# A change to a kernel

A Trainium2 kernel in raw Bass. Each change is traced through the code before it is run; then its result is given, and at the end why.

## The inputs

From the reference program:

~~~python
kernel_name = 'mk_recurrent_d2_jaxref_r8_09d4a2'
~~~

The reference program's inputs, by name, type and shape:

~~~text
L0_attn_x: float32 [1, 1024, 256]
L0_attn_wq: float32 [256, 16, 128]
L0_attn_wk: float32 [256, 16, 128]
L0_attn_wv: float32 [256, 16, 128]
L0_attn_wo: float32 [16, 128, 256]
L0_attn_q_scale: float32 [128]
L0_attn_k_scale: float32 [128]
L0_ffn_router_w: float32 [32, 256]
L0_ffn_e_bias: float32 [32]
L0_ffn_W_gate: float32 [32, 256, 128]
L0_ffn_W_up: float32 [32, 256, 128]
L0_ffn_W_down: float32 [32, 128, 256]
L0_ffn_shared_gate: float32 [256, 256]
L0_ffn_shared_up: float32 [256, 256]
L0_ffn_shared_down: float32 [256, 256]
L1_attn_Wq: float32 [256, 128]
L1_attn_Wk: float32 [256, 128]
L1_attn_Wkg1: float32 [256, 16]
L1_attn_Wkg2: float32 [16, 128]
L1_attn_bkg2: float32 [128]
L1_attn_Wv: float32 [256, 256]
L1_attn_Wg: float32 [256, 256]
L1_attn_bg: float32 [256]
L1_attn_Wo: float32 [256, 256]
L1_attn_ln1_w: float32 [256]
L1_attn_ln2_w: float32 [256]
L1_attn_W1: float32 [256, 704]
L1_attn_W3: float32 [256, 704]
L1_attn_W2: float32 [704, 256]
L1_ffn_router_w: float32 [256, 64]
L1_ffn_router_bias: float32 [64]
L1_ffn_wg: float32 [64, 256, 64]
L1_ffn_wu: float32 [64, 256, 64]
L1_ffn_wd: float32 [64, 64, 256]
L1_ffn_swg: float32 [2, 256, 256]
L1_ffn_swu: float32 [2, 256, 256]
L1_ffn_swd: float32 [2, 256, 256]
~~~

## The kernel

This version passes the check below. Parts that the changes do not touch are left out, as marked.

~~~python
import concourse.bass as bass
import numpy as np
from concourse import mybir
from contextlib import ExitStack
F32 = mybir.dt.float32
F16 = mybir.dt.float16
ALU = mybir.AluOpType
ACT = mybir.ActivationFunctionType
AX = mybir.AxisListType
P = 128
T = 1024
NT = T // P
D = 256
# ... lines 14 to 16 left out
H, HD = 16, 128
# ... lines 18 to 87 left out
def layer_norm(nc, env, tag, x, xn, xnT):
    sem, ident, psum = env["sem"], env["ident"], env["psum"]
    with ExitStack() as local:
# ... lines 91 to 94 left out
        inv = local.enter_context(nc.sbuf_tensor(tag + "_inv", [P, NT], F32))
        stats_done, mv_done, var_ready, std_ready = (sem(tag + s) for s in ("_st", "_mv", "_var", "_std"))
        inv_done, xn_ready, xT_ready, evac_done = (sem(tag + s) for s in ("_inv", "_xn", "_xT", "_ev"))
        with nc.Block() as block:
# ... lines 99 to 116 left out
            def _(act):
                act.wait_ge(var_ready, 1)
                act.activation(std[:, :], var[:, :], ACT.Sqrt).then_inc(std_ready, 1)
                for n in range(NT):
                    act.wait_ge(xT_ready, n + 1)
                    act.activation(xnT[:, :, n * P:(n + 1) * P],
                                   psum[:, n % 2, 0:D].rearrange("p (c t) -> p c t", c=DC),
                                   ACT.Copy).then_inc(evac_done, 1)
# ... lines 125 to 152 left out
def route0(nc, env, router_w, e_bias):
# ... lines 154 to 156 left out
    with ExitStack() as local:
# ... lines 158 to 174 left out
        with nc.Block() as block:
# ... lines 176 to 198 left out
            def _(act):
                act.wait_ge(rwT_ready, 1)
                act.activation(rwT[:, :, :], turned, ACT.Copy).then_inc(rwT_done, 1)
# ... lines 202 to 240 left out
def experts0(nc, env, w_gate, w_up, w_down):
# ... lines 242 to 246 left out
    with ExitStack() as local:
# ... lines 248 to 253 left out
        with nc.Block() as block:
            @block.tensor
            def _(pe):
                for c in range(DC):
                    for k, (at, size) in enumerate(cuts):
                        bank = c * len(cuts) + k
                        for n in range(NT):
                            slots = member[:, n, :, :].rearrange("p e c -> p (e c)")[:, at:at + size]
                            pe.matmul(psum[:, bank, 0:size], xn_h[:, n, c * P:(c + 1) * P], slots,
                                      start=(n == 0), stop=False)
                            last = pe.matmul(psum[:, bank, 0:size], xn_l[:, n, c * P:(c + 1) * P], slots,
# ... lines 265 to 273 left out
            def _(act):
                for c in range(DC):
                    for k, (at, size) in enumerate(cuts):
                        bank = c * len(cuts) + k
                        act.wait_ge(gathered, bank + 1)
                        act.activation(xgT[:, c, at:at + size], psum[:, bank, 0:size], ACT.Copy).then_inc(xg_done, 1)
# ... lines 280 to 345 left out
def combine0(nc, env, shared_gate, shared_up, shared_down):
# ... lines 347 to 350 left out
    with ExitStack() as local:
# ... lines 352 to 359 left out
        with nc.Block() as block:
# ... lines 361 to 365 left out
            def _(pe):
# ... lines 367 to 374 left out
                for step in range(2 * IC):
                    t, ic = step // IC, step % IC
                    bank = 4 + 2 * (step % 2)
                    if step >= 2:
                        pe.wait_ge(h_ready, step - 1)
                    for j in range(2):
                        for c in range(DC):
                            last = pe.matmul(psum[:, bank + j, :], w3T[j][:, c, ic * P:(ic + 1) * P],
# ... lines 383 to 385 left out
            def _(act):
                for i in range(3):
                    act.wait_ge(wT_ready, i + 1)
                    act.activation(w3T[i][:, :, :], psum[:, i, :].rearrange("p (c x) -> p c x", c=2),
                                   ACT.Copy).then_inc(wT_done, 1)
# ... lines 391 to 410 left out
                for s in range(ST):
                    if s >= 2:
                        pe.wait_ge(yl_done, s - 1)
                    for c in range(DC):
                        last = pe.transpose(psum[:, s % 2, c * P:(c + 1) * P], yT[:, c, s * P:(s + 1) * P], ident[:, :])
                    last.then_inc(y_ready, 1)
                for n in range(NT):
                    slots = member[:, n, :, :].rearrange("p e c -> p (e c)")
                    for k, (at, size) in enumerate(mcuts):
                        step = 2 * n + k
                        if step >= 2:
                            pe.wait_ge(m_done, step - 1)
                        for s in range(at, at + size):
                            out = psum[:, 2 + k, :].bitcast(F16)[:, (s - at) * P:(s - at + 1) * P]
                            last = pe.transpose(out, slots[:, s * P:(s + 1) * P], ident16[:, :])
                        last.then_inc(m_ready, 1)
                    pe.wait_ge(m_done, 2 * n + 2)
                    if n == 0:
                        pe.wait_ge(yl_done, ST)
                    if n >= 2:
                        pe.wait_ge(o_done, n - 1)
                    out = psum[:, 4 + n % 2, 0:D]
                    for s in range(ST):
                        pe.matmul(out, turned[n % 2][:, s, :], yw_h[:, s, :], start=(s == 0), stop=False)
                        pe.matmul(out, turned[n % 2][:, s, :], yw_l[:, s, :], start=False, stop=False)
                    for ic in range(IC):
                        last = pe.matmul(out, hT[:, ic, n * P:(n + 1) * P], w3T[2][:, ic, :],
                                         start=False, stop=(ic == IC - 1))
                    last.then_inc(o_ready, 1)
            @block.scalar
            def _(act):
                for n in range(NT):
                    for k, (at, size) in enumerate(mcuts):
                        act.wait_ge(m_ready, 2 * n + k + 1)
                        if n >= 2:
                            act.wait_ge(o_ready, n - 1)
                        act.copy(turned[n % 2][:, at:at + size, :].rearrange("p s x -> p (s x)").bitcast(F32),
                                 psum[:, 2 + k, 0:size * P // 2]).then_inc(m_done, 1)
                for n in range(NT):
                    act.wait_ge(o_done, n + 1)
                    act.activation(gate0[:, n, :], gate0[:, n, :], ACT.Silu)
            @block.vector
            def _(dve):
                for s in range(ST):
                    dve.wait_ge(y_ready, s + 1)
                    dve.tensor_scalar(yw_h[:, s, :], psum[:, s % 2, 0:D], w_slot[:, s:s + 1], None,
                                      ALU.mult).then_inc(yh_done, 1)
                    dve.wait_ge(yh_done, s + 1)
                    dve.scalar_tensor_tensor(yw_l[:, s, :], psum[:, s % 2, 0:D], w_slot[:, s:s + 1], yw_h[:, s, :],
                                             ALU.mult, ALU.subtract).then_inc(yl_done, 1)
                for n in range(NT):
                    dve.wait_ge(o_ready, n + 1)
                    dve.tensor_copy(gate0[:, n, :], psum[:, 4 + n % 2, 0:D]).then_inc(o_done, 1)
def mixture0(nc, env, w):
    with ExitStack() as local:
        def tmp(name, shape, dt=F32):
            return local.enter_context(nc.sbuf_tensor(name, shape, dt))
        env["member"] = tmp("member", [P, NT, E0, CAP], F16)
        env["wk_h"], env["wk_l"] = tmp("wk_h", [P, NT, E0], F16), tmp("wk_l", [P, NT, E0], F16)
        env["yT"] = tmp("yT", [P, DC, SLOTS])
        env["w_slot"] = tmp("w_slot", [P, ST])
        xn_h, xn_l = tmp("xn_h", [P, NT, D], F16), tmp("xn_l", [P, NT, D], F16)
        env["xn_h"], env["xn_l"] = xn_h, xn_l
        split16(nc, env, "xn0tok", [(env["xn"][:, :, :], xn_h[:, :, :], xn_l[:, :, :])])
        route0(nc, env, w["L0_ffn_router_w"], w["L0_ffn_e_bias"])
        experts0(nc, env, w["L0_ffn_W_gate"], w["L0_ffn_W_up"], w["L0_ffn_W_down"])
        combine0(nc, env, w["L0_ffn_shared_gate"], w["L0_ffn_shared_up"], w["L0_ffn_shared_down"])
def store_tokens(nc, env, tag, out, tile):
    stored = env["sem"](tag + "_stored")
    with nc.Block() as block:
        @block.sync
        def _(sp):
            sp.dma_start(out.rearrange("(n p) d -> p n d", p=P), tile[:, :, :]).then_inc(stored, 16)
            sp.wait_ge(stored, 16)
def attention0(nc, env, w):
    sem, psum, ident, ident16 = env["sem"], env["psum"], env["ident"], env["ident16"]
    xT_h, xT_l, oT_h, oT_l = (env[k] for k in ("xT_h", "xT_l", "oT_h", "oT_l"))
    wq, wk, wv = (w["L0_attn_" + k].rearrange("(c p) h d -> p c h d", p=P) for k in ("wq", "wk", "wv"))
    SIDE = [("qk", 0), ("qk", 1), ("qk", 2), ("qk", 3), ("turn", 0), ("v", 0), ("turn", 1), ("v", 1),
            ("turn", 2), ("turn", 3)]
# ... lines 491 to 497 stand in the diff
    V_LAST = SIDE.index(("v", 1))
    LOWS = [i for i, (kind, _) in enumerate(SIDE) if kind != "qk"]
    QT = NT
    KT = NT
    PROB = 4096.0
    S_BANK, T_BANK, O_BANK, SIDE_BANK = 0, 4, 6, 7
    with ExitStack() as local:
        def tmp(name, shape, dt=F32):
            return local.enter_context(nc.sbuf_tensor("a0_" + name, shape, dt))
        wf = [tmp(f"wf{b}", [P, DC, 3, HD]) for b in range(2)]
        w_h = [tmp(f"wh{b}", [P, DC, 3, HD], F16) for b in range(2)]
        w_l = [tmp(f"wl{b}", [P, DC, 3, HD], F16) for b in range(2)]
        qk = tmp("qk", [P, NT, 2, HD])
        sq = tmp("sq", [P, NT, 2, HD])
        ss, power, rnorm = tmp("ss", [P, NT * 2]), tmp("power", [P, NT * 2]), tmp("rnorm", [P, NT * 2])
        qkT_h = [tmp(f"qkTh{b}", [P, 2, T], F16) for b in range(2)]
        qkT_l = [tmp(f"qkTl{b}", [P, 2, T], F16) for b in range(2)]
        v_h = [tmp(f"vh{b}", [P, NT, HD], F16) for b in range(2)]
        v_l = [tmp(f"vl{b}", [P, NT, HD], F16) for b in range(2)]
        lifts = tmp("lifts", [P, 2])
        scales = tmp("scales", [P, 2])
        qk_scale = tmp("qk_scale", [P, 2])
        nmax, total, tsc, rtot = (tmp(n, [P, 2]) for n in ("nmax", "total", "tsc", "rtot"))
        ex = [tmp(f"ex{b}", [P, T]) for b in range(2)]
        pr = [tmp(f"pr{b}", [P, 2, T], F16) for b in range(2)]
        pT = [tmp(f"pT{b}", [P, 2, KT, HALF], F16) for b in range(2)]
        w_loaded = [sem(f"a0_wld{b}") for b in range(2)]
        scale_loaded = [sem(f"a0_sld{b}") for b in range(2)]
        (scale_ready, w_scaled, w_high, w_ready, side_ready, side_high, side_free, sq_ready, ss_ready,
         var_ready, pow_ready, r_ready, qkn_ready, s_ready, max_ready, exp_ready, tsc_ready, rt_ready, ph_ready,
         p_ready, t_ready, pT_ready, pv_ready, o_high, o_free) = (sem("a0_" + s) for s in (
             "sc", "ws", "wh", "wr", "sr", "sh", "sf", "sq", "ss", "vr", "pw", "rr", "qn", "s", "mx", "ex",
             "ts", "rt", "ph", "p", "t", "pT", "pv", "oh", "of"))
        def heads(engine, head):
            head(0, 0, True, False)
            with engine.Fori(0, (H - 2) // 2) as i:
                for b in range(2):
                    head(2 * i + 1 + b, (1 + b) % 2, False, False)
            head(H - 1, (H - 1) % 2, False, True)
        def sides(m, part, job, t):
            for s in PLAN[m][part]:
                job(t, s)
        with nc.Block() as block:
            @block.sync
            def _(sp):
                for i, name in enumerate(("L0_attn_q_scale", "L0_attn_k_scale")):
                    sp.dma_start(scales[:, i:i + 1], w[name].rearrange("(p a) -> p a", a=1)).then_inc(scale_loaded[i], 16)
                def load(h, b):
                    for j, src in enumerate((wq, wk, wv)):
                        sp.dma_start(wf[b][:, :, j, :], src[:, :, bass.ds(h, 1), :].rearrange("p c o d -> p c (o d)"))\
                          .then_inc(w_loaded[b], 16)
                load(0, 0)
                load(1, 1)
                with sp.Fori(0, (H - 2) // 2) as i:
                    for b in range(2):
                        sp.wait_ge(w_ready, 2 * i + b + 1)
                        load(2 * i + b + 2, b)
            @block.gpsimd
            def _(pool):
                pool.memset(power[:, :], -0.5).then_inc(pow_ready, 1)
                pool.memset(lifts[:, 0:1], WSCALE).then_inc(pow_ready, 1)
                pool.memset(lifts[:, 1:2], 1.0 / WSCALE).then_inc(pow_ready, 1)
                pool.wait_ge(scale_loaded[0], 16)
                pool.wait_ge(scale_loaded[1], 16)
                pool.tensor_tensor(qk_scale[:, 0:1], scales[:, 0:1], scales[:, 1:2], ALU.mult).then_inc(scale_ready, 1)
                pool.memset(qk_scale[:, 1:2], 1.0).then_inc(scale_ready, 1)
                pool.wait_ge(pow_ready, 3)
                def split_weights(t, b, loads):
                    pool.wait_ge(w_loaded[b], 48 * loads)
                    if not isinstance(t, int) or t >= 2:
                        pool.wait_ge(side_ready, NS * (t - 2) + V_LAST + 1)
                    lift = lifts[:, 0:1].to_broadcast([P, DC * 3 * HD])
                    flat, high = (x.rearrange("p c j d -> p (c j d)") for x in (wf[b][:, :, :, :], w_h[b][:, :, :, :]))
                    pool.tensor_tensor(high, flat, lift, ALU.mult).then_inc(w_high, 1)
                    pool.wait_ge(w_high, t + 1)
                    pool.tensor_tensor(flat, flat, lift, ALU.mult).then_inc(w_scaled, 1)
                    pool.wait_ge(w_scaled, t + 1)
                    pool.tensor_tensor(w_l[b][:, :, :, :], wf[b][:, :, :, :], w_h[b][:, :, :, :],
# ... lines 576 to 582 stand in the diff
                    pool.tensor_tensor(rnorm[:, :], rnorm[:, :], lifts[:, 1:2].to_broadcast([P, NT * 2]),
                                       ALU.mult).then_inc(r_ready, 1)
                    pool.wait_ge(r_ready, 2 * t + 2)
                    flat = qk[:, :, :, :].rearrange("p n j d -> p (n j) d")
                    pool.tensor_tensor(flat, flat, bcast(rnorm[:, :], 2, HD), ALU.mult).then_inc(qkn_ready, 1)
                split_weights(0, 0, 1)
                split_weights(1, 1, 1)
                normalise(0)
                with pool.Fori(0, (H - 2) // 2) as i:
                    for b in range(2):
                        normalise(2 * i + b + 1)
                        split_weights(2 * i + b + 2, b, i + 2)
                normalise(H - 1)
            @block.tensor
            def _(pe):
                def side(t, s, b):
                    kind, g = SIDE[s]
                    if not (isinstance(t, int) and t == 0 and s == 0):
                        pe.wait_ge(side_free, NS * t + s)
                    out = psum[:, SIDE_BANK, :]
                    if kind == "turn":
                        if g == 0:
                            pe.wait_ge(qkn_ready, t + 1)
                        for k in range(4):
                            last = pe.transpose(out[:, k * P:(k + 1) * P], qk[:, 4 * (g % 2) + k, g // 2, :], ident[:, :])
                    else:
                        if s == 0:
                            pe.wait_ge(w_ready, t + 1)
                        tiles, j0, j1 = (2, 0, 2) if kind == "qk" else (4, 2, 3)
                        cols = (j1 - j0) * HD
                        for k in range(tiles):
                            n = g * tiles + k
                            dst = out[:, k * cols:(k + 1) * cols]
                            for c in range(DC):
                                xh, xl = (x[:, c, n * P:(n + 1) * P] for x in (xT_h, xT_l))
                                wh, wl = (x[b][:, c, j0:j1, :].rearrange("p j d -> p (j d)") for x in (w_h, w_l))
                                pe.matmul(dst, xh, wh, start=(c == 0), stop=False)
                                pe.matmul(dst, xh, wl, start=False, stop=False)
                                last = pe.matmul(dst, xl, wh, start=False, stop=(c == DC - 1))
                    last.then_inc(side_ready, 1)
                def scores(t, m, b):
                    if m == 0:
                        pe.wait_ge(side_free, NS * t + TURN_LAST + 1)
                    if not (isinstance(t, int) and t == 0 and m < 2):
                        pe.wait_ge(exp_ready, QT * t + m - 1)
                    qh, ql = (x[b][:, 0, m * P:(m + 1) * P] for x in (qkT_h, qkT_l))
                    bank = S_BANK + 2 * (m % 2)
                    kh, kl = ([x[b][:, 1, f * HALF:(f + 1) * HALF] for f in range(2)] for x in (qkT_h, qkT_l))
                    for f in range(2):
                        pe.matmul(psum[:, bank + f, :], qh, kh[f], start=True, stop=False)
                    for f in range(2):
                        pe.matmul(psum[:, bank + f, :], qh, kl[f], start=False, stop=False)
                    for f in range(2):
                        last = pe.matmul(psum[:, bank + f, :], ql, kh[f], start=False, stop=True)
                    last.then_inc(s_ready, 1)
                def turn(t, m):
                    pe.wait_ge(p_ready, QT * t + m + 1)
                    if not (isinstance(t, int) and t == 0 and m == 0):
                        pe.wait_ge(pT_ready, QT * t + m)
                    for part in range(2):
                        for k in range(KT):
                            out = psum[:, T_BANK + part, :].bitcast(F16)[:, k * P:(k + 1) * P]
                            last = pe.transpose(out, pr[m % 2][:, part, k * P:(k + 1) * P], ident16[:, :])
                    last.then_inc(t_ready, 1)
                def values(t, g, piece, b):
                    if piece == 0:
                        pe.wait_ge(pT_ready, QT * t + 4 * g + 4)
                        pe.wait_ge(side_free, NS * t + V_LAST + 1)
                        if not (isinstance(t, int) and t == 0 and g == 0):
                            pe.wait_ge(o_free, 2 * t + g)
                    out = psum[:, O_BANK, :]
                    for k in (2 * piece, 2 * piece + 1):
                        ph, pl = (pT[g][:, part, k, :] for part in range(2))
                        pe.matmul(out, v_h[b][:, k, :], ph, start=(k == 0), stop=False)
                        pe.matmul(out, v_h[b][:, k, :], pl, start=False, stop=False)
                        last = pe.matmul(out, v_l[b][:, k, :], ph, start=False, stop=(k == KT - 1))
                    if piece == 3:
                        last.then_inc(pv_ready, 1)
                def head(t, b, first, end):
                    nb = 1 - b
                    for m in range(QT):
                        if not end:
                            sides(m, 0, lambda u, s: side(u, s, nb), t + 1)
                        if m < QT - 1:
                            scores(t, m + 1, b)
                        elif not end:
                            scores(t + 1, 0, nb)
                        if m > 0:
                            turn(t, m - 1)
                        elif not first:
                            turn(t - 1, QT - 1)
                        if not end:
                            sides(m, 1, lambda u, s: side(u, s, nb), t + 1)
                        for g, piece in VALUES.get(m, []):
                            if g == 0:
                                values(t, g, piece, b)
                            elif not first:
                                values(t - 1, g, piece, nb)
                for s in range(NS):
                    side(0, s, 0)
                scores(0, 0, 0)
                heads(pe, head)
                turn(H - 1, QT - 1)
                for piece in range(4):
                    values(H - 1, 1, piece, (H - 1) % 2)
            @block.scalar
            def _(act):
                def side(t, s, b):
                    kind, g = SIDE[s]
                    act.wait_ge(side_ready, NS * t + s + 1)
                    bank = psum[:, SIDE_BANK, :]
                    later = not isinstance(t, int)
                    if kind == "qk":
                        if s == 0 and (later or t > 0):
                            act.wait_ge(side_ready, NS * (t - 1) + TURN_LAST + 1)
                        act.activation(qk[:, 2 * g:2 * g + 2, :, :].rearrange("p n j d -> p (n j d)"), bank,
                                               ACT.Copy).then_inc(side_free, 1)
                    elif kind == "turn":
                        j, at = g // 2, (g % 2) * HALF
                        act.activation(qkT_h[b][:, j, at:at + HALF], bank, ACT.Copy,
                                       scale=qk_scale[:, j:j + 1]).then_inc(side_high, 1)
                    else:
                        if g == 0 and (later or t >= 2):
                            act.wait_ge(pv_ready, 2 * t - 2)
                        act.activation(v_h[b][:, 4 * g:4 * g + 4, :].rearrange("p n d -> p (n d)"), bank, ACT.Copy,
                                       scale=1.0 / WSCALE).then_inc(side_high, 1)
                def exps(t, m):
                    act.wait_ge(max_ready, QT * t + m + 1)
                    if not (isinstance(t, int) and t == 0 and m < 2):
                        act.wait_ge(p_ready, QT * t + m - 1)
                    bank = S_BANK + 2 * (m % 2)
                    act.activation(ex[m % 2][:, :], psum[:, bank:bank + 2, :].rearrange("p a b -> p (a b)"), ACT.Exp,
                                   bias=nmax[:, m % 2:m % 2 + 1], accum_out=total[:, m % 2:m % 2 + 1]).then_inc(exp_ready, 1)
                def turned(t, m):
                    act.wait_ge(t_ready, QT * t + m + 1)
                    if m % 4 == 0 and (not isinstance(t, int) or t > 0):
                        act.wait_ge(pv_ready, 2 * (t - 1) + m // 4 + 1)
                    dst = pT[m // 4][:, :, :, (m % 4) * P:(m % 4 + 1) * P].bitcast(F32)
                    src = psum[:, T_BANK:T_BANK + 2, :].rearrange("p a (k q) -> p a k q", k=KT)
                    act.copy(dst, src).then_inc(pT_ready, 1)
                def outputs(t, g):
                    act.wait_ge(pv_ready, 2 * t + g + 1)
                    act.activation(oT_h[:, bass.ds(t, 1), g * HALF:(g + 1) * HALF],
                                   psum[:, O_BANK:O_BANK + 1, :], ACT.Copy, scale=1.0 / PROB).then_inc(o_high, 1)
                def head(t, b, first, end):
                    nb = 1 - b
                    for m in range(QT):
                        if not end:
                            sides(m, 0, lambda u, s: side(u, s, nb), t + 1)
                        if m > 0:
                            turned(t, m - 1)
                        elif not first:
                            turned(t - 1, QT - 1)
                        if m < QT - 1:
                            exps(t, m + 1)
                        elif not end:
                            exps(t + 1, 0)
                        if not end:
                            sides(m, 1, lambda u, s: side(u, s, nb), t + 1)
                        if not first and m == 3:
                            outputs(t - 1, 1)
                        if m == 7:
                            outputs(t, 0)
                act.wait_ge(scale_ready, 2)
                for s in range(NS):
                    side(0, s, 0)
                exps(0, 0)
                heads(act, head)
                turned(H - 1, QT - 1)
                outputs(H - 1, 1)
            @block.vector
            def _(dve):
                def side(t, s, b):
                    kind, g = SIDE[s]
                    bank = psum[:, SIDE_BANK, :]
                    if kind == "qk":
                        return
                    dve.wait_ge(side_high, len(LOWS) * t + LOWS.index(s) + 1)
                    if kind == "turn":
                        j, at = g // 2, (g % 2) * HALF
                        dve.scalar_tensor_tensor(qkT_l[b][:, j, at:at + HALF], bank, qk_scale[:, j:j + 1],
                                                 qkT_h[b][:, j, at:at + HALF], ALU.mult, ALU.subtract).then_inc(side_free, 1)
                    else:
                        four = slice(4 * g, 4 * g + 4)
                        dve.scalar_tensor_tensor(v_l[b][:, four, :].rearrange("p n d -> p (n d)"), bank, 1.0 / WSCALE,
# ... lines 768 to 774 stand in the diff
                                      ALU.add).then_inc(var_ready, 1)
                def maxima(t, m):
                    dve.wait_ge(s_ready, QT * t + m + 1)
                    if not (isinstance(t, int) and t == 0 and m < 2):
                        dve.wait_ge(exp_ready, QT * t + m - 1)
                    bank = S_BANK + 2 * (m % 2)
                    dve.tensor_reduce(nmax[:, m % 2:m % 2 + 1], psum[:, bank:bank + 2, :].rearrange("p a b -> p (a b)"),
                                      AX.X, ALU.max, negate=True).then_inc(max_ready, 1)
                def split(t, m):
                    k = m % 2
                    dve.wait_ge(exp_ready, QT * t + m + 1)
                    dve.tensor_scalar(tsc[:, k:k + 1], total[:, k:k + 1], 1.0 / PROB, None, ALU.mult).then_inc(tsc_ready, 1)
                    dve.wait_ge(tsc_ready, QT * t + m + 1)
                    dve.reciprocal(rtot[:, k:k + 1], tsc[:, k:k + 1]).then_inc(rt_ready, 1)
                    dve.wait_ge(rt_ready, QT * t + m + 1)
                    if not (isinstance(t, int) and t == 0 and m < 2):
                        dve.wait_ge(t_ready, QT * t + m - 1)
                    dve.tensor_scalar(pr[k][:, 0, :], ex[k][:, :], rtot[:, k:k + 1], None, ALU.mult).then_inc(ph_ready, 1)
                    dve.wait_ge(ph_ready, QT * t + m + 1)
                    dve.scalar_tensor_tensor(pr[k][:, 1, :], ex[k][:, :], rtot[:, k:k + 1], pr[k][:, 0, :],
                                             ALU.mult, ALU.subtract).then_inc(p_ready, 1)
                def outputs(t, g):
                    dve.wait_ge(o_high, 2 * t + g + 1)
                    at = (slice(None), bass.ds(t, 1), slice(g * HALF, (g + 1) * HALF))
                    dve.scalar_tensor_tensor(oT_l[at], psum[:, O_BANK:O_BANK + 1, :], 1.0 / PROB, oT_h[at],
                                             ALU.mult, ALU.subtract).then_inc(o_free, 1)
                def head(t, b, first, end):
                    nb = 1 - b
                    for m in range(QT):
                        if not first and m in (0, 4):
                            outputs(t - 1, m // 4)
                        if not end:
                            sides(m, 0, lambda u, s: side(u, s, nb), t + 1)
                        if not end and m == NORM_SLOT:
                            squares(t + 1)
                        if m < QT - 1:
                            maxima(t, m + 1)
                        elif not end:
                            maxima(t + 1, 0)
                        if not end:
                            sides(m, 1, lambda u, s: side(u, s, nb), t + 1)
                        split(t, m)
                for s in range(NS):
                    if s == QK_LAST + 1:
                        squares(0)
                    side(0, s, 0)
                maxima(0, 0)
                heads(dve, head)
                outputs(H - 1, 0)
                outputs(H - 1, 1)
def project0(nc, env, w):
    sem, psum = env["sem"], env["psum"]
    oT_h, oT_l, x, gate0 = (env[k] for k in ("oT_h", "oT_l", "x", "gate0"))
    with ExitStack() as local:
        def tmp(name, shape, dt=F32):
            return local.enter_context(nc.sbuf_tensor("p0_" + name, shape, dt))
        HQ = 4
        wf = [tmp(f"wf{b}", [P, HQ, D]) for b in range(2)]
        wo_h, wo_l = tmp("wo_h", [P, H, D], F16), tmp("wo_l", [P, H, D], F16)
        sg = [tmp(f"sg{b}", [P, D]) for b in range(2)]
        loaded = [sem(f"p0_ld{b}") for b in range(2)]
        wh_ready, w_ready, y_ready, sg_ready, x_ready = (sem("p0_" + s) for s in ("wh", "w", "y", "sg", "x"))
        wo = w["L0_attn_wo"].rearrange("h d e -> d h e")
        with nc.Block() as block:
            @block.sync
            def _(sp):
                for q in range(H // HQ):
                    if q >= 2:
                        sp.wait_ge(w_ready, q - 1)
                    sp.dma_start(wf[q % 2][:, :, :], wo[:, q * HQ:(q + 1) * HQ, :]).then_inc(loaded[q % 2], 16)
            @block.scalar
            def _(act):
                for q in range(H // HQ):
                    act.wait_ge(loaded[q % 2], 16 * (q // 2 + 1))
                    act.activation(wo_h[:, q * HQ:(q + 1) * HQ, :], wf[q % 2][:, :, :], ACT.Copy,
                                   scale=WSCALE).then_inc(wh_ready, 1)
            @block.vector
            def _(dve):
                for q in range(H // HQ):
                    dve.wait_ge(wh_ready, q + 1)
                    part = (slice(None), slice(q * HQ, (q + 1) * HQ))
# ... lines 856 to 877 left out
def gated_linear_attention(nc, env, w):
# ... lines 879 to 883 left out
    with ExitStack() as outer:
# ... lines 885 to 887 left out
        ms, inv, sq = keep("ms", [P, NT]), keep("inv", [P, NT]), keep("sq", [P, D])
# ... lines 889 to 891 left out
        def rms_turned(tag, source, which, xT):
            ss_done, ms_done, rt_done, inv_done, xr_ready, t_ready, evac = (
                sem(tag + s) for s in ("ss", "ms", "rt", "iv", "xr", "t", "e"))
            with ExitStack() as inner:
                xr = inner.enter_context(nc.sbuf_tensor(tag + "_xr", [P, NT, D], F32))
                with nc.Block() as block:
# ... lines 898 to 907 left out
                    def _(act):
                        for n in range(NT):
                            if n:
                                act.wait_ge(ss_done, n)
                            act.activation(sq[:, :], source[:, n, :], ACT.Square, accum_out=ms[:, n:n + 1]).then_inc(ss_done, 1)
# ... lines 913 to 915 left out
                        for n in range(NT):
                            act.wait_ge(t_ready, n + 1)
                            for c in range(DC):
                                last = act.activation(xT[:, c, n * P:(n + 1) * P], psum[:, n % 2, c * P:(c + 1) * P],
                                                      ACT.Copy, scale=ln[:, which, c:c + 1])
# ... lines 921 to 930 left out
        with ExitStack() as local:
# ... lines 932 to 965 left out
            with nc.Block() as block:
# ... lines 967 to 999 left out
                def two(bank):
                    return psum[:, bank:bank + 2, :].rearrange("p a b -> p (a b)")
                @block.scalar
                def _(act):
                    chain = Chain(act, act_done)
                    act.wait_ge(mid_ready, 1)
                    act.activation(mid[:, :], psum[0:G1, 0:2, :].rearrange("p a b -> p (a b)"), ACT.Copy).then_inc(mid_done, 1)
                    act.wait_ge(q_ready, 1)
                    act.activation(qT[:, :], two(2), ACT.Copy).then_inc(qk_done, 1)
                    act.wait_ge(q_ready, 2)
                    act.activation(kT[:, :], two(4), ACT.Copy, scale=float(GV) ** -0.5).then_inc(qk_done, 1)
                    act.wait_ge(z_ready, 1)
                    act.wait_ge(w_loaded[6], 16)
                    chain(act.activation(z[:, :], two(6), ACT.Identity, bias=bg2[:, 0:1]))
# ... lines 1014 to 1018 left out
                    for cv in range(2):
                        act.wait_ge(v_ready, cv + 1)
                        act.activation(v_h[:, cv, :], two(2 * cv), ACT.Copy).then_inc(vh_done, 1)
# ... lines 1022 to 1024 left out
                def _(dve):
                    dve.wait_ge(act_done, 4)
                    dve.scalar_tensor_tensor(z[:, :], z[:, :], 0.0, e[:, :], ALU.min, ALU.subtract).then_inc(dve_done, 1)
                    for cv in range(2):
                        dve.wait_ge(vh_done, cv + 1)
                        dve.tensor_tensor(v_l[:, cv, :], two(2 * cv), v_h[:, cv, :], ALU.subtract).then_inc(v_free, 1)
# ... lines 1031 to 1041 left out
            with nc.Block() as block:
                @block.tensor
                def _(pe):
                    def spread_values(s):
# ... lines 1046 to 1048 left out
                        for half in range(2):
                            cols = slice(half * HALF, (half + 1) * HALF)
# ... lines 1051 to 1085 left out
                def _(act):
                    for cv in range(2):
                        act.wait_ge(o_step, 8 * (cv + 1))
                        act.activation(oT[:, cv, :], psum[:, 4 + 2 * cv:6 + 2 * cv, :].rearrange("p a b -> p (a b)"),
                                       ACT.Copy).then_inc(oT_done, 1)
            t_ready, o_done = sem("g3_t"), sem("g3_o")
            with nc.Block() as block:
# ... lines 1093 to 1101 left out
                def _(act):
                    for n in range(NT):
                        act.wait_ge(t_ready, n + 1)
                        act.activation(o[:, n, :].rearrange("p (h c d) -> p c d h", c=2, d=8),
                                       psum[:, n % 2, 0:D].rearrange("p (c d h) -> p c d h", c=2, d=8), ACT.Copy).then_inc(o_done, 1)
        with ExitStack() as local:
# ... lines 1108 to 1113 left out
            wo_loaded, dve_done, sq_done, rt_done, og_ready, t_ready, evac, y_ready, s_done = (
                sem("g4_" + s) for s in ("wl", "d", "sq", "rt", "og", "t", "e", "y", "s"))
            oh = o[:, :, :].rearrange("p n (h d) -> p (n h) d", h=GH)
            with nc.Block() as block:
# ... lines 1118 to 1137 left out
                def _(act):
                    act.wait_ge(dve_done, 3)
                    act.activation(big[:, :, :], oh, ACT.Square).then_inc(sq_done, 1)
                    act.wait_ge(dve_done, 5)
                    act.activation(std[:, :], var[:, :], ACT.Sqrt).then_inc(rt_done, 1)
                    for n in range(NT):
                        act.wait_ge(t_ready, n + 1)
                        act.activation(ogT[:, :, n * P:(n + 1) * P], psum[:, n % 2, 0:D].rearrange("p (c t) -> p c t", c=DC),
                                       ACT.Copy).then_inc(evac, 1)
# ... lines 1147 to 1225 left out
def route1(nc, env, router_w, router_bias, comb_dram):
    sem, psum, ident, xnT = env["sem"], env["psum"], env["ident"], env["xnT"]
    with ExitStack() as local:
# ... lines 1229 to 1240 left out
        with nc.Block() as block:
# ... lines 1242 to 1261 left out
            def _(act):
# ... lines 1263 to 1265 left out
                act.activation(combT[:, :], psum[0:E1, 2:4, :].rearrange("p a b -> p (a b)"), ACT.Copy).then_inc(ct_ready, 1)
# ... lines 1267 to 1284 left out
def mixture1(nc, env, w, out):
# ... lines 1286 to 1292 left out
    with ExitStack() as local:
# ... lines 1294 to 1324 left out
        with nc.Block() as block:
# ... lines 1326 to 1362 left out
            def _(pe):
                def gate_up(s, b, half):
# ... lines 1365 to 1369 left out
                    cols = slice(half * HALF, (half + 1) * HALF)
# ... lines 1371 to 1406 left out
            def _(act):
                def split_high(s, b, loads):
# ... lines 1409 to 1411 left out
                    act.activation(w_h[b][:, :, :], wf[b][:, :, :], ACT.Copy, scale=WSCALE).then_inc(wh_ready, 1)
# ... lines 1413 to 1418 left out
                def high(s, b, half):
# ... lines 1420 to 1423 left out
                    act.activation(h_h[2 * b + half][:, :], hf[half][:, :], ACT.Copy).then_inc(hh_ready, 1)
# ... lines 1425 to 1442 left out
                for half in range(2):
                    for c in range(DC):
                        last = act.activation(yT[:, c, half * HALF:(half + 1) * HALF], psum[:, 2 * c + half, :], ACT.Copy,
# ... lines 1446 to 1553 left out
~~~

## The check

Each version is built for the chip and then run in the instruction-level simulator with its race detector on. The run must end, and the outputs must be finite and agree with the reference within bounds. A version can fail by a data race, a semaphore race, a deadlock, NaN or inf, wrong values, a read of memory that it has not written, or a refusal by the build. The simulator fills memory that was never written with NaN and refuses most reads of bytes that still belong to an earlier tile. The race detector takes semaphore waits and drains, with what follows from them, as order. Queue order serves between TensorE's matmuls and transposes, except in the row-tile case below; on another engine it does not order a compute instruction's write after an earlier compute instruction's read, whatever the distance. It also counts as data races, when nothing orders them, two engines on one PSUM bank and 32-partition quadrant, reads included; two matmuls from different row tiles of one tiling mode into one bank and quadrant; and two Pool instructions in which different Q7 cores both read or both write the same 16 partitions, the cores being counted from each operand's start partition. A wait on an engine's compute instruction covers its earlier compute instructions. Most reads of SBUF or PSUM bytes last written under another tensor's name are refused, padding included.

## Change 1, to the kernel above

~~~diff
--- before.py
+++ after.py
@@ -491,7 +491,7 @@
     PLAN = {0: ([0], [1]), 1: ([2], [3]), 2: ([], []), 3: ([], []), 4: ([4], [5]), 5: ([6], [7]),
             6: ([8], [9]), 7: ([], [])}
     VALUES = {2: [(1, 0), (1, 1)], 3: [(1, 2), (1, 3)], 5: [(0, 0)], 6: [(0, 1)], 7: [(0, 2), (0, 3)]}
-    NORM_SLOT = 3
+    NORM_SLOT = 2
     NS = len(SIDE)
     QK_LAST = SIDE.index(("qk", 3))
     TURN_LAST = SIDE.index(("turn", 3))
@@ -576,7 +576,6 @@
                                        ALU.subtract).then_inc(w_ready, 1)
                 def normalise(t):
                     pool.wait_ge(side_free, NS * t + QK_LAST + 1)
-                    pool.tensor_tensor(sq[:, :, :, :], qk[:, :, :, :], qk[:, :, :, :], ALU.mult).then_inc(sq_ready, 1)
                     pool.wait_ge(var_ready, t + 1)
                     pool.tensor_tensor(rnorm[:, :], ss[:, :], power[:, :], ALU.pow).then_inc(r_ready, 1)
                     pool.wait_ge(r_ready, 2 * t + 1)
@@ -768,7 +767,7 @@
                                                  v_h[b][:, four, :].rearrange("p n d -> p (n d)"),
                                                  ALU.mult, ALU.subtract).then_inc(side_free, 1)
                 def squares(t):
-                    dve.wait_ge(sq_ready, t + 1)
+                    dve.wait_ge(sq_ready, 4 * t + 4)
                     dve.reduce_sum(ss[:, :], sq[:, :, :, :].rearrange("p n j d -> p (n j) d"), AX.X).then_inc(ss_ready, 1)
                     dve.wait_ge(ss_ready, t + 1)
                     dve.tensor_scalar(ss[:, :], ss[:, :], 1.0 / (HD * WSCALE * WSCALE), RMS_EPS0, ALU.mult,
~~~

### Trace

1. The diff, hunk by hunk.
 - Hunk 1: `NORM_SLOT` goes from 3 to 2. It sets the m at which the vector `head` calls `squares(t + 1)`.
 - Hunk 2: in the Pool `normalise`, the `tensor_tensor(sq, qk, qk, ALU.mult)` with `.then_inc(sq_ready, 1)` is removed. It touches `sq`, `qk`, `sq_ready`.
 - Hunk 3: in the vector `squares`, the wait becomes `dve.wait_ge(sq_ready, 4 * t + 4)`. It was `t + 1`.

2. Who increments `sq_ready` after the change? The name comes from the `sem("a0_" + s)` tuple, so it is local to `attention0`. The scalar `side` for "qk" reads `act.activation(qk[:, 2 * g:2 * g + 2, :, :]..., bank, ACT.Copy).then_inc(side_free, 1)`: it increments `side_free` only. The "turn" and "v" branches increment `side_high`. The scalar `exps`, `turned` and `outputs` increment `exp_ready`, `pT_ready`, `o_high`. No line there touches `sq_ready`.

3. The other engines of the block. Sync: `scale_loaded`, `w_loaded`. Pool: `pow_ready`, `scale_ready`, `w_high`, `w_scaled`, `w_ready`, `r_ready`, `qkn_ready`; the tail of the weight split and `normalise` are printed in the diff. Tensor: `side_ready`, `s_ready`, `t_ready`, `pv_ready`. Vector: `side_free`, `ss_ready`, `var_ready`, `max_ready`, `tsc_ready`, `rt_ready`, `ph_ready`, `p_ready`, `o_free`. The block of `attention0` is printed whole once the diff context fills its gaps (491 to 497, 576 to 582, 768 to 774), so there is no unseen line that could increment `sq_ready`. The new threshold 4 * t + 4 fits four increments per head, one for each of the four "qk" sides, but no such increments are printed.

4. Who writes `sq`? The tile `sq = tmp("sq", [P, NT, 2, HD])` was written only by the removed Pool multiply. Its remaining use is `dve.reduce_sum(ss[:, :], sq[...], AX.X)`. Would this read of never-written bytes come first? It stands behind the `sq_ready` wait on the same queue, so it is reached only if that wait passes.

5. First trip by hand. `SIDE` has 10 entries; `QK_LAST` is 3, so the vector prologue calls `squares(0)` at s == 4, before any `side` with effect. It waits for `sq_ready` >= 4, with the semaphore at 0 and no incrementer. Vector stops there.

6. Do the others then stop? Tensor issues sides 0 to 3 as `side_free` climbs to 4 from scalar. Side 4 is ("turn", 0): it waits `side_free` >= 4, which holds, then `qkn_ready` >= 1. That comes from the end of Pool's `normalise(0)`, which first waits `side_free` >= 4 and then `var_ready` >= 1. `var_ready` comes from the last instruction of `squares(0)` on vector, behind the stopped wait. So Pool, tensor and then scalar (at `side_ready` >= 5) all wait. Sync loads heads 0 and 1 and, in its first loop trips, waits `w_ready` 1 and 2, which `split_weights` of 0 and 1 give; it then loads heads 2 and 3 and waits for `w_ready` 3, which Pool never reaches. Nothing outside the block runs meanwhile.

7. Does the semaphore have a nonzero value at entry? Could an earlier function leave 4 in it? The name "a0_sq" is used in this tuple alone among printed lines, and the passing code counted from `t + 1`, with 1 at t = 0, after a single increment. An entry value of 4 would have let the old `squares(0)` read `sq` before Pool wrote it, so 0 is the consistent value.

8. The move of `NORM_SLOT` to 2. `PLAN` puts side 2 and side 3 at m = 1, so at m = 2 the four "qk" sides of head t + 1 have been queued on scalar; `squares(t + 1)` after them would be consistent with per-side increments. With `TURN` sides at m = 4 the results are still ahead of their readers. This hunk alone closes no cycle, but it is never reached, since the loop starts after the prologue.

9. Weighing. The one certain event is the wait `sq_ready` >= 4 in `squares(0)` with no increment left: it holds on every schedule, and it comes before the unwritten read of `sq`, which would otherwise be the next fault. No operand is new, so no legality question arises for the build. The forecast is that the run does not end: vector waits for ever and the other engines wait behind it.

Verdict before the run: it deadlocks (chance of passing: 2 in 100).

### Result

The version deadlocked.

~~~text
DeadlockException: Deadlock detected!
simulate(): machine quiescent with 64 timeline(s) still parked — deadlock:
  core 0 I-1556: parked on SemWait { wait: SyncWait { sync_type: semaphore, id: 164, ant_name: Some("a0_vr"), wait_mode: sem_ge_imm, wait_value: Some(1), wait_reg: None }, receive_overhead_ns: 35 }
  core 0 I-1699: parked on SemWait { wait: SyncWait { sync_type: semaphore, id: 167, ant_name: Some("a0_qn"), wait_mode: sem_ge_imm, wait_value: Some(1), wait_reg: None }, receive_overhead_ns: 29 }
[cut]
~~~

## Trying a fix

Steps 5 and 6 found it: `a0_vr` at 1 is Pool's wait in `normalise(0)`, `a0_qn` at 1 is the tensor engine's at ("turn", 0). The message is cut before any `sq_ready` wait. The scalar "qk" side must supply four squares per head.

~~~diff
--- before.py
+++ after.py
@@ -695,4 +695,6 @@
                         if s == 0 and (later or t > 0):
                             act.wait_ge(side_ready, NS * (t - 1) + TURN_LAST + 1)
+                        act.activation(sq[:, 2 * g:2 * g + 2, :, :].rearrange("p n j d -> p (n j d)"), bank,
+                                       ACT.Square).then_inc(sq_ready, 1)
                         act.activation(qk[:, 2 * g:2 * g + 2, :, :].rearrange("p n j d -> p (n j d)"), bank,
                                                ACT.Copy).then_inc(side_free, 1)
~~~

Four squares per head meet `4 * t + 4`. Each reads the bank before the copy whose `side_free` releases it, so the tensor engine's wait covers both reads. Rewriting `sq` follows the old `reduce_sum` through `var_ready`, `qkn_ready` and the `TURN_LAST` wait, which also orders `ss` and `rnorm`. At `NORM_SLOT` 2, sides 2 and 3 need only vector work queued earlier. The remaining risk, a small one, is rounding of `ACT.Square`. Chance of passing: 93 in 100.

The patched version passed the check.

The pass confirms that four increments per head meet `4 * t + 4` and that the Square's `sq` writes stay ordered and leave the outputs within the bounds; the patched version was not run on a chip. The patch cures the fault with no added wait and keeps every hunk. Each "qk" `side_free` now comes behind two reads of the bank. `NORM_SLOT` at 2 was not tested alone.

## Why change 1 failed

The deciding rule comes from the code: a wait for at least a count passes only if enough increments can arrive. Before the change, Pool's multiply raised `sq_ready` once per head, so `t + 1` was met, and the same increment told the vector engine that `sq` was written. A chip would hang too (not run); the Trainium skill's page on debugging hangs names unsatisfiable semaphore waits as a usual cause.

The trace in hindsight. The forecast was right. Steps 2, 3, 5 and 6 decided it, and they hold. Step 7's entry value of 0 was inferred from the passing code's count; the deadlock settles that it was below 4. The second fault named in step 4, the read of a never-written `sq`, sat behind the stopped wait and was not met; the patched version does not have it, since its `ACT.Square` writes `sq`. Step 8's view that the move of `NORM_SLOT` closes no cycle agrees with the pass of the patched version, which keeps it beside the `ACT.Square`.

To carry over. When a change deletes an instruction that increments a semaphore, or raises the threshold of a wait on one, list every remaining increment of that semaphore and every remaining writer of the buffer it guarded, and compare the count that can arrive without passing each wait with that wait's value.
